# A change to a kernel

A Trainium2 kernel in raw Bass. Each change is traced through the code before it is run; then its result is given, and at the end why.

## The inputs

From the reference program:

~~~python
kernel_name = 'mk_flamingo_gated_d1_seqx_r8_361fb1'
~~~

The reference program's inputs, by name, type and shape:

~~~text
x: float32 [8, 128, 512]
ctx_4096: float32 [8, 128, 512]
mask_BxSxS2_bk0: bool [8, 128, 128]
g_xattn: float32 [1]
g_ffn: float32 [1]
L0_xattn_position_bias: float32 [32, 128, 128]
L0_xattn_ln_weight: float32 [512]
L0_xattn_w_q: float32 [4096, 512]
L0_xattn_w_k: float32 [4096, 512]
L0_xattn_w_v: float32 [4096, 512]
L0_xattn_w_out: float32 [512, 4096]
L0_ffn_W_base: float32 [512, 512]
L0_ffn_b_base: float32 [512]
L0_ffn_W_router: float32 [8, 512]
L0_ffn_A: float32 [8, 16, 512]
L0_ffn_B: float32 [8, 512, 16]
~~~

## The kernel

This version passes the check below. Parts that the changes do not touch are left out, as marked.

~~~python
from contextlib import ExitStack
import concourse.bass as bass
from concourse import mybir
F32 = mybir.dt.float32
F32R = mybir.dt.float32r
U8 = mybir.dt.uint8
U32 = mybir.dt.uint32
ALU = mybir.AluOpType
ACT = mybir.ActivationFunctionType
AX = mybir.AxisListType
P = 128
B = 8
D = 512
DC = D // P
H = 32
HALF = B // 2
W = HALF * P
PAIRS = H // 2
STEPS = 4 * PAIRS
E = 8
R = 16
ER = E * R
EPS = 1e-5
SCALING = 32 / R
MASKED = 1e30
def flamingo_block(nc, x, ctx_t, mask, gates, bias, ln_w, w_qk, w_v, w_o, w_base, w_lora, w_up, b_base, out):
    stack = ExitStack()
    with stack:
        def sb(name, shape, dt=F32):
            return stack.enter_context(nc.sbuf_tensor(name, shape, dt))
        def sem(name):
            return stack.enter_context(nc.semaphore(name))
# ... lines 33 to 38 left out
        v_hi = sb("v_hi", [P, B, 2 * P], F32R)
        v_lo = sb("v_lo", [P, B, 2 * P], F32R)
        at_hi = sb("at_hi", [P, 4, W], F32R)
        at_lo = sb("at_lo", [P, 4, W], F32R)
# ... lines 43 to 47 left out
        wv_hi = sb("wv_hi", [P, DC, 2 * P], F32R)
        wv_lo = sb("wv_lo", [P, DC, 2 * P], F32R)
        wo_hi = sb("wo_hi", [P, 2, D], F32R)
        wo_lo = sb("wo_lo", [P, 2, D], F32R)
        q_hi = sb("q_hi", [P, W], F32R)
        q_lo = sb("q_lo", [P, W], F32R)
        k_hi = sb("k_hi", [P, W], F32R)
        k_lo = sb("k_lo", [P, W], F32R)
        sc = sb("sc", [P, W])
        pr = sb("pr", [P, W])
        pt_hi = sb("pt_hi", [P, W], F32R)
        pt_lo = sb("pt_lo", [P, W], F32R)
        bias_sb = sb("bias_sb", [P, 2, P])
        bm = sb("bm", [P, HALF, P])
        mask8 = sb("mask8", [P, B, P], U8)
        mneg = sb("mneg", [P, B, P])
        allowed = sb("allowed", [P, B])
        ident = sb("ident", [P, P])
# ... lines 66 to 81 left out
        top = sb("top", [P, HALF, 8])
        top_i = sb("top_i", [P, HALF, 8], U32)
        top_f = sb("top_f", [P, HALF, 2])
        tw = sb("tw", [P, HALF, 2])
        hot = sb("hot", [P, 2, HALF, E])
        comb = sb("comb", [P, HALF, E])
        bb = sb("bb", [P, D])
        ps_q, ps_k, ps_s, ps_t, ps_v, ps_a, ps_o0, ps_o1 = [
            stack.enter_context(nc.psum_tensor(f"ps_{n}", [P, W], F32))
            for n in ("q", "k", "s", "t", "v", "a", "o0", "o1")]
        ps_o = [ps_o0, ps_o1]
        ps_x = [[ps_s, ps_t, ps_o0, ps_o1],
                [ps_a, ps_t, ps_o0, ps_o1]]
        ps_x1 = [ps_t, ps_q, ps_s, ps_v, ps_t, ps_o1, ps_t, ps_o1]
        ps_lora = [ps_k, ps_q]
        ps_base = [ps_s, ps_v, ps_a, ps_o0]
        x_in = [sem("x_in0"), sem("x_in1")]
        ctx_in = [sem("ctx_in0"), sem("ctx_in1")]
        mask_in, small_in, bb_in = sem("mask_in"), sem("small_in"), sem("bb_in")
        wqk_in = [sem("wqk_in0"), sem("wqk_in1")]
        wv_in, wo_in, bias_in = sem("wv_in"), sem("wo_in"), sem("bias_in")
        lora_in, base_in, up_in = sem("lora_in"), sem("base_in"), sem("up_in")
# ... lines 104 to 107 left out
        xr_used, xt_hi_ok, xt_lo_ok = sem("xr_used"), sem("xt_hi_ok"), sem("xt_lo_ok")
        ct_hi_ok, ct_lo_ok = sem("ct_hi_ok"), sem("ct_lo_ok")
        wqk_hi_ok = [sem("wqk_hi_ok0"), sem("wqk_hi_ok1")]
        wqk_lo_ok = [sem("wqk_lo_ok0"), sem("wqk_lo_ok1")]
        wv_hi_ok, wv_lo_ok, wo_hi_ok, wo_lo_ok = sem("wv_hi_ok"), sem("wv_lo_ok"), sem("wo_hi_ok"), sem("wo_lo_ok")
        q_ps, k_ps, s_ps, t_ps, v_ps, a_ps, o_ps = [sem(n) for n in ("q_ps", "k_ps", "s_ps", "t_ps", "v_ps", "a_ps", "o_ps")]
        q_hi_ok, q_lo_ok, k_hi_ok, k_lo_ok = [sem(n) for n in ("q_hi_ok", "q_lo_ok", "k_hi_ok", "k_lo_ok")]
        pt_hi_ok, pt_lo_ok, v_hi_ok, v_lo_ok = [sem(n) for n in ("pt_hi_ok", "pt_lo_ok", "v_hi_ok", "v_lo_ok")]
        at_hi_ok, at_lo_ok = sem("at_hi_ok"), sem("at_lo_ok")
        bm_ok, biased, nmax_ok, exp_ok, inv_ok, pr_ok, acc_ok = [
            sem(n) for n in ("bm_ok", "biased", "nmax_ok", "exp_ok", "inv_ok", "pr_ok", "acc_ok")]
        bn1_ok, mv1_ok, rstd1_ok, x1n_ok = [sem(n) for n in ("bn1_ok", "mv1_ok", "rstd1_ok", "x1n_ok")]
        x1t_ps, x1t_hi_ok, x1t_lo_ok = sem("x1t_ps"), sem("x1t_hi_ok"), sem("x1t_lo_ok")
        bg_ok, x1b_ok = sem("bg_ok"), sem("x1b_ok")
        ffn_hi_ok, ffn_lo_ok = sem("ffn_hi_ok"), sem("ffn_lo_ok")
        lora_ps, base_ps, route, lexp_ok, hw_ok = [sem(n) for n in ("lora_ps", "base_ps", "route", "lexp_ok", "hw_ok")]
        hwt_ps, hwt_hi_ok, hwt_lo_ok, y_ps, y_ok = [sem(n) for n in ("hwt_ps", "hwt_hi_ok", "hwt_lo_ok", "y_ps", "y_ok")]
        ctx_raw = res[:, :, :].rearrange("p b d -> p (b d)").rearrange("p (h c n) -> p h c n", h=2, c=DC)
        xr_buf = [sc[:, :], pr[:, :], raw_o[:, 0:D], raw_o[:, D:2 * D]]
        base_hi = wqk_hi[:, :, :].rearrange("p h n -> p (h n)").rearrange("p (c n) -> p c n", c=DC)
        base_lo = wqk_lo[:, :, :].rearrange("p h n -> p (h n)").rearrange("p (c n) -> p c n", c=DC)
        LW = ER + E
        lora_hi = wv_hi[:, :, :].rearrange("p c n -> p (c n)")[:, 0:DC * LW].rearrange("p (c n) -> p c n", c=DC)
        lora_lo = wv_lo[:, :, :].rearrange("p c n -> p (c n)")[:, 0:DC * LW].rearrange("p (c n) -> p c n", c=DC)
        up_hi, up_lo = q_hi, q_lo
        hw = bm
        ROUTE_SHIFTED = 4
        ROUTE_STEPS = 24
        def wqk(w, hp, which, c):
            at = (which * DC + c) * P
            return w[:, hp, at:at + P]
        def three_passes(pe, dst, pairs, first=True, last=True):
            n, total = 0, 3 * len(pairs)
            for (l_hi, l_lo), (r_hi, r_lo) in pairs:
                for a, b in ((l_hi, r_hi), (l_hi, r_lo), (l_lo, r_hi)):
                    mm = pe.matmul(dst, a, b, start=first and n == 0, stop=last and n == total - 1)
                    n += 1
            return mm
        def batches(i):
            return (2 * i, 2 * i + 1)
        block = stack.enter_context(nc.Block())
        @block.sync
        def _(sp):
            sp.dma_start(acc[:, 0:HALF, :], x[:, 0:HALF, :]).then_inc(x_in[0], 16)
            sp.dma_start(raw_v[:, :], w_v[0, :, :]).then_inc(wv_in, 16)
            sp.dma_start(acc[:, HALF:B, :], x[:, HALF:B, :]).then_inc(x_in[1], 16)
            sp.dma_start(raw_qk[:, 0, :], w_qk[0, :, :]).then_inc(wqk_in[0], 16)
            sp.dma_start(raw_qk[:, 1, :], w_qk[1, :, :]).then_inc(wqk_in[1], 16)
            sp.dma_start(mask8[:, :, :], mask).then_inc(mask_in, 16)
            sp.dma_start(bias_sb[:, :, :], bias[0, :, :, :]).then_inc(bias_in, 16)
            sp.dma_start(bb[:, :], b_base).then_inc(bb_in, 16)
            sp.wait_ge(xr_used, B)
            sp.dma_start(raw_o[:, :], w_o[0, :, :]).then_inc(wo_in, 16)
            with sp.Fori(0, PAIRS - 1) as i:
                sp.wait_ge(wv_lo_ok, i + 1)
                sp.dma_start(raw_v[:, :], w_v[i + 1, :, :]).then_inc(wv_in, 16)
                for hp in range(2):
                    sp.wait_ge(wqk_lo_ok[hp], i + 1)
                    sp.dma_start(raw_qk[:, hp, :], w_qk[2 * i + (2 + hp), :, :]).then_inc(wqk_in[hp], 16)
                sp.wait_ge(wo_lo_ok, i + 1)
                sp.dma_start(raw_o[:, :], w_o[i + 1, :, :]).then_inc(wo_in, 16)
                sp.wait_ge(bm_ok, 4 * i + 4)
                sp.dma_start(bias_sb[:, :, :], bias[i + 1, :, :, :]).then_inc(bias_in, 16)
            sp.wait_ge(wv_lo_ok, PAIRS)
            sp.dma_start(raw_v[:, 0:DC * LW], w_lora).then_inc(lora_in, 16)
            sp.wait_ge(wqk_lo_ok[0], PAIRS)
            sp.wait_ge(wqk_lo_ok[1], PAIRS)
            sp.dma_start(raw_qk[:, :, :].rearrange("p h n -> p (h n)"), w_base).then_inc(base_in, 16)
            sp.wait_ge(wo_lo_ok, PAIRS)
            sp.dma_start(raw_o[:, 0:D], w_up).then_inc(up_in, 16)
            for t in range(B):
                sp.wait_ge(y_ok, t + 1)
                sp.dma_start(out[:, t, :], res[:, t, :]).then_inc(stored, 16)
            sp.wait_ge(stored, 16 * B)
        @block.gpsimd
        def _(pool):
            pool.memset(ident[:, :], 0.0).then_inc(ident_zero, 1)
            pool.wait_ge(ident_zero, 1)
            pool.affine_select(out=ident[:, :], in_=ident[:, :], compare_op=ALU.not_equal, fill=1.0,
                               base=0, pattern=[[-1, P]], channel_multiplier=1).then_inc(ident_ok, 1)
            for e in range(E):
                pool.memset(expert[:, e:e + 1], float(e)).then_inc(consts_ok, 1)
            pool.memset(half_pow[:, :, :], -0.5).then_inc(consts_ok, 1)
            pool.wait_ge(consts_ok, E + 1)
            steps = [0]
            def link(op):
                op.then_inc(pool_chain, 1)
                steps[0] += 1
                pool.wait_ge(pool_chain, steps[0])
            for h in range(2):
                own = slice(HALF * h, HALF * h + HALF)
                pool.wait_ge(mv_ok, HALF * h + HALF)
                mean, var = mv[:, own, 0], mv[:, own, 1]
                link(pool.tensor_scalar(scales[:, 0, own], var, EPS, 0.0, ALU.add, ALU.add))
                link(pool.tensor_scalar(scales[:, 1, own], scales[:, 0, own], EPS, 0.0, ALU.mult, ALU.add))
                link(pool.tensor_tensor(scales[:, 1, own], scales[:, 1, own], var, ALU.add))
                link(pool.tensor_tensor(scales[:, :, own], scales[:, :, own], half_pow[:, :, :], ALU.pow))
                link(pool.tensor_tensor(shift[:, own], mean, scales[:, 1, own], ALU.mult))
                pool.tensor_scalar(shift[:, own], shift[:, own], -1.0, 0.0, ALU.mult, ALU.add).then_inc(scales_ok, 1)
            pool.wait_ge(mask_in, 16)
            pool.tensor_scalar(mneg[:, :, :], mask8[:, :, :], -1.0, MASKED, ALU.add, ALU.mult).then_inc(mneg_ok, 1)
            pool.wait_ge(mneg_ok, 1)
            def mask_step(s, j, g):
                if j == 0:
                    pool.wait_ge(bias_in, 16 * g + 16)
                own = slice(HALF * (j // 2), HALF * (j // 2) + HALF)
                head_bias = bias_sb[:, j % 2:j % 2 + 1, :].to_broadcast([P, HALF, P])
                pool.tensor_tensor(bm[:, :, :], head_bias, mneg[:, own, :], ALU.add).then_inc(bm_ok, 1)
            mask_step(0, 0, 0)
            pool.wait_ge(biased, 1)
            mask_step(1, 1, 0)
            with pool.Fori(0, PAIRS - 1) as i:
                for n, (j, g) in enumerate(((2, i), (3, i), (0, i + 1), (1, i + 1))):
                    s = 4 * i + (2 + n)
                    pool.wait_ge(biased, s)
                    mask_step(s, j, g)
            for s in range(STEPS - 2, STEPS):
                pool.wait_ge(biased, s)
                mask_step(s, s % 4, PAIRS - 1)
            for h in range(2):
                own = slice(HALF * h, HALF * h + HALF)
                pool.wait_ge(mv1_ok, HALF * h + HALF)
                link(pool.tensor_scalar(scales[:, 0, own], mv[:, own, 1], EPS, 0.0, ALU.add, ALU.add))
                pool.tensor_tensor(scales[:, 0, own], scales[:, 0, own], half_pow[:, 0, :], ALU.pow).then_inc(rstd1_ok, 1)
                if h == 0:
                    pool.wait_ge(bg_ok, 1)
                pool.wait_ge(x1n_ok, HALF * h + HALF)
                for t in range(HALF * h, HALF * h + HALF):
                    pool.tensor_tensor(acc[:, t, :], acc[:, t, :], bb[:, :], ALU.add).then_inc(x1b_ok, 1)
        @block.scalar
        def _(act):
# ... lines 239 to 242 left out
            def ctx_part(h):
                act.wait_ge(ctx_in[h], 16)
                act.activation(ct_hi[:, :, W * h:W * h + W], ctx_raw[:, h, :, :], ACT.Copy).then_inc(ct_hi_ok, 1)
            def split_wqk(hp, g):
                act.wait_ge(wqk_in[hp], 16 * g + 16)
                act.activation(wqk_hi[:, hp, :], raw_qk[:, hp, :], ACT.Copy).then_inc(wqk_hi_ok[hp], 1)
            def split_wv(g):
                act.wait_ge(wv_in, 16 * g + 16)
                act.activation(wv_hi[:, :, :], raw_v[:, :], ACT.Copy).then_inc(wv_hi_ok, 1)
            def split_wo(g):
                act.wait_ge(wo_in, 16 * g + 16)
                act.activation(wo_hi[:, :, :], raw_o[:, :], ACT.Copy).then_inc(wo_hi_ok, 1)
            def split_q(s):
                act.wait_ge(q_ps, s + 1)
                act.activation(q_hi[:, :], ps_q[:, :], ACT.Copy).then_inc(q_hi_ok, 1)
            def split_k(s):
                act.wait_ge(k_ps, s + 1)
                act.activation(k_hi[:, :], ps_k[:, :], ACT.Copy).then_inc(k_hi_ok, 1)
            def split_v(u, i):
                act.wait_ge(v_ps, u + 1)
                act.activation(v_hi[:, 2 * i:2 * i + 2, :], ps_v[:, :], ACT.Copy).then_inc(v_hi_ok, 1)
            def scale_tokens(h):
                act.wait_ge(scales_ok, h + 1)
                for t in range(HALF * h, HALF * h + HALF):
                    if h == 1:
                        act.wait_ge(xr_used, t - HALF + 1)
                    act.activation(xr_buf[t % HALF], acc[:, t, :], ACT.Identity, bias=shift[:, t:t + 1],
                                   scale=scales[:, 1, t:t + 1]).then_inc(xr_ok, 1)
            def token_hi(h):
                act.wait_ge(xr_used, HALF * h + HALF)
                for c in range(DC):
                    act.activation(xt_hi[:, c, W * h:W * h + W], ps_x[h][c][:, :], ACT.Copy,
                                   scale=lnw[:, c:c + 1]).then_inc(xt_hi_ok, 1)
# ... lines 276 to 290 left out
            def slot(s, j, g, qk=True, v=True):
                if j == 2 and v:
                    act.wait_ge(v_ps, s + 2)
                    split_wv(g + 1)
                act.wait_ge(nmax_ok, s + 1)
                for k in range(HALF):
                    own = slice(P * k, P * k + P)
                    last = act.activation(pr[:, own], sc[:, own], ACT.Exp, bias=nmax[:, k:k + 1], accum_out=sums[:, k:k + 1])
                last.then_inc(exp_ok, 1)
                if qk:
                    split_q(s + 1)
                if j == 2:
                    split_wo(g)
                if qk:
                    split_k(s + 1)
                act.wait_ge(t_ps, s + 1)
                act.activation(pt_hi[:, :], ps_t[:, :], ACT.Copy).then_inc(pt_hi_ok, 1)
                if j >= 2 and v:
                    split_wqk(j - 2, g + 1)
                if v:
                    split_v(s + 2, (j + 2) % 4)
                act.wait_ge(a_ps, s + 1)
                act.activation(at_hi[:, j, :], ps_a[:, :], ACT.Copy).then_inc(at_hi_ok, 1)
            slot(0, 0, 0)
            slot(1, 1, 0)
            with act.Fori(0, PAIRS - 1) as i:
                slot(4 * i + 2, 2, i)
                slot(4 * i + 3, 3, i)
                slot(4 * i + 4, 0, i + 1)
                slot(4 * i + 5, 1, i + 1)
            act.wait_ge(lora_in, 16)
            act.activation(lora_hi, raw_v[:, 0:DC * LW], ACT.Copy).then_inc(ffn_hi_ok, 1)
            slot(STEPS - 2, 2, PAIRS - 1, v=False)
            act.wait_ge(base_in, 16)
            act.activation(base_hi, raw_qk[:, :, :].rearrange("p h n -> p (h n)"), ACT.Copy).then_inc(ffn_hi_ok, 1)
            slot(STEPS - 1, 3, PAIRS - 1, qk=False, v=False)
            act.wait_ge(up_in, 16)
            act.activation(up_hi[:, :], raw_o[:, 0:D], ACT.Copy).then_inc(ffn_hi_ok, 1)
            def x1_hi(h):
                for t in range(HALF * h, HALF * h + HALF):
                    act.wait_ge(x1t_ps, t + 1)
                    act.activation(xt_hi[:, :, P * t:P * t + P], ps_x1[t][:, :], ACT.Copy).then_inc(x1t_hi_ok, 1)
            def router_exp(h):
                act.wait_ge(route, ROUTE_STEPS * h + ROUTE_SHIFTED)
                act.activation(lg[:, :, :], lg[:, :, :], ACT.Exp).then_inc(lexp_ok, 1)
            def hwt_hi(h):
                act.wait_ge(hwt_ps, h + 1)
                act.activation(pt_hi[:, :], ps_t[:, :], ACT.Copy).then_inc(hwt_hi_ok, 1)
            x1_hi(0)
            router_exp(0)
            x1_hi(1)
            hwt_hi(0)
            router_exp(1)
            hwt_hi(1)
        @block.vector
        def _(ve):
            def lo(dst, src, hi):
                return ve.tensor_tensor(dst, src, hi.bitcast(F32), ALU.subtract)
            def moments(batch_range, bn_sem, mv_sem):
                for t in batch_range:
                    ve.bn_stats(stats[:, t, :], acc[:, t, :]).then_inc(bn_sem, 1)
                for t in batch_range:
                    ve.wait_ge(bn_sem, t + 1)
                    ve.bn_aggr(mv[:, t, :], stats[:, t, :]).then_inc(mv_sem, 1)
            def start_sum(h):
                ve.wait_ge(tanh_ok, 1)
                ve.wait_ge(xr_ok, HALF * h + HALF)
                for t in range(HALF * h, HALF * h + HALF):
                    ve.tensor_scalar(res[:, t, :], acc[:, t, :], mv[:, t, 0:1], scales[:, 0, t:t + 1],
                                     ALU.subtract, ALU.mult).then_inc(ln_ok, 1)
                for t in range(HALF * h, HALF * h + HALF):
                    ve.wait_ge(ln_ok, t + 1)
                    ve.scalar_tensor_tensor(acc[:, t, :], res[:, t, :], tg[:, 0:1], acc[:, t, :],
                                            ALU.mult, ALU.add).then_inc(acc_ok, 1)
            def ctx_part(h):
                ve.wait_ge(ct_hi_ok, h + 1)
                lo(ct_lo[:, :, W * h:W * h + W], ctx_raw[:, h, :, :], ct_hi[:, :, W * h:W * h + W]).then_inc(ct_lo_ok, 1)
            def split_wqk(hp, g):
                ve.wait_ge(wqk_hi_ok[hp], g + 1)
                lo(wqk_lo[:, hp, :], raw_qk[:, hp, :], wqk_hi[:, hp, :]).then_inc(wqk_lo_ok[hp], 1)
            def split_wv(g):
                ve.wait_ge(wv_hi_ok, g + 1)
                lo(wv_lo[:, :, :], raw_v[:, :].rearrange("p (c n) -> p c n", c=DC), wv_hi[:, :, :]).then_inc(wv_lo_ok, 1)
            def split_wo(g):
                ve.wait_ge(wo_hi_ok, g + 1)
                lo(wo_lo[:, :, :], raw_o[:, :].rearrange("p (c n) -> p c n", c=2), wo_hi[:, :, :]).then_inc(wo_lo_ok, 1)
            def split_q(s):
                ve.wait_ge(q_hi_ok, s + 1)
                lo(q_lo[:, :], ps_q[:, :], q_hi[:, :]).then_inc(q_lo_ok, 1)
            def split_k(s):
                ve.wait_ge(k_hi_ok, s + 1)
                lo(k_lo[:, :], ps_k[:, :], k_hi[:, :]).then_inc(k_lo_ok, 1)
            def split_v(u, i):
                ve.wait_ge(v_hi_ok, u + 1)
                own = slice(2 * i, 2 * i + 2)
                lo(v_lo[:, own, :], ps_v[:, :].rearrange("p (b n) -> p b n", b=2), v_hi[:, own, :]).then_inc(v_lo_ok, 1)
            def token_lo(h):
                for c in range(DC):
                    ve.wait_ge(xt_hi_ok, DC * h + c + 1)
                    own = slice(W * h, W * h + W)
                    ve.scalar_tensor_tensor(xt_lo[:, c, own], ps_x[h][c][:, :], lnw[:, c:c + 1],
                                            xt_hi[:, c, own].bitcast(F32), ALU.mult, ALU.subtract).then_inc(xt_lo_ok, 1)
            def accumulate(w, i):
                for n, t in enumerate(batches(i)):
                    ve.wait_ge(o_ps, 2 * w + (n + 1))
                    ve.scalar_tensor_tensor(acc[:, t, :], ps_o[n][:, :], tg[:, 0:1], acc[:, t, :],
                                            ALU.mult, ALU.add).then_inc(acc_ok, 1)
# ... lines 398 to 413 left out
            ve.tensor_reduce(allowed[:, :], mask8[:, :, :], AX.X, ALU.max).then_inc(allowed_ok, 1)
            token_lo(1)
            ve.wait_ge(allowed_ok, 1)
            def slot(s, j, g, qk=True, v=True, o=True, while_exp=None, while_pt=None, after_pt=None):
                ve.wait_ge(s_ps, s + 1)
                ve.wait_ge(bm_ok, s + 1)
                ve.tensor_tensor(sc[:, :], ps_s[:, :], bm[:, :, :].rearrange("p b k -> p (b k)"), ALU.add).then_inc(biased, 1)
                ve.wait_ge(biased, s + 1)
                ve.tensor_reduce(nmax[:, :], sc[:, :].rearrange("p (b k) -> p b k", b=HALF), AX.X, ALU.max,
                                 negate=True).then_inc(nmax_ok, 1)
                if j == 2 and v:
                    split_wv(g + 1)
                if while_exp:
                    while_exp()
                ve.wait_ge(exp_ok, s + 1)
                ve.reciprocal(rinv[:, :], sums[:, :]).then_inc(inv_ok, 1)
                ve.wait_ge(inv_ok, s + 1)
                for k in range(HALF):
                    own = slice(P * k, P * k + P)
                    t = HALF * (j // 2) + k
                    last = ve.tensor_scalar(pr[:, own], pr[:, own], rinv[:, k:k + 1], allowed[:, t:t + 1],
                                            ALU.mult, ALU.mult)
                last.then_inc(pr_ok, 1)
                if qk:
                    split_q(s + 1)
                if j == 2:
                    split_wo(g)
                if qk:
                    split_k(s + 1)
                if while_pt:
                    while_pt()
                ve.wait_ge(pt_hi_ok, s + 1)
                lo(pt_lo[:, :], ps_t[:, :], pt_hi[:, :]).then_inc(pt_lo_ok, 1)
                if after_pt:
                    after_pt()
                if j >= 2 and v:
                    split_wqk(j - 2, g + 1)
                if v:
                    split_v(s + 2, (j + 2) % 4)
                ve.wait_ge(at_hi_ok, s + 1)
                lo(at_lo[:, j, :], ps_a[:, :], at_hi[:, j, :]).then_inc(at_lo_ok, 1)
                if o:
                    accumulate(s - 2, (j + 2) % 4)
            slot(0, 0, 0, o=False)
            start_sum(0)
            slot(1, 1, 0, o=False)
            start_sum(1)
# ... lines 461 to 466 left out
            ve.wait_ge(ffn_hi_ok, 1)
            lo(lora_lo, raw_v[:, 0:DC * LW].rearrange("p (c n) -> p c n", c=DC), lora_hi).then_inc(ffn_lo_ok, 1)
            accumulate(STEPS - 3, 1)
            ve.wait_ge(acc_ok, B + 2 * (STEPS - 2))
# ... lines 471 to 473 left out
            def center1(h):
                ve.wait_ge(rstd1_ok, h + 1)
                for t in range(HALF * h, HALF * h + HALF):
                    ve.tensor_scalar(res[:, t, :], acc[:, t, :], mv[:, t, 0:1], scales[:, 0, t:t + 1],
                                     ALU.subtract, ALU.mult).then_inc(x1n_ok, 1)
            def x1_lo(h):
                for t in range(HALF * h, HALF * h + HALF):
                    ve.wait_ge(x1t_hi_ok, t + 1)
                    own = slice(P * t, P * t + P)
                    lo(xt_lo[:, :, own], ps_x1[t][:, :].rearrange("p (c n) -> p c n", c=DC),
                       xt_hi[:, :, own]).then_inc(x1t_lo_ok, 1)
            steps = [0]
            def link(op, wait=True):
                op.then_inc(route, 1)
                steps[0] += 1
                if wait:
                    ve.wait_ge(route, steps[0])
            def spread(ap, n):
                return ap.unsqueeze(2).to_broadcast([P, HALF, n])
# ... lines 493 to 522 left out
                    hidden = ps_lora[n][:, 0:2 * LW].rearrange("p (b n) -> p b n", b=2)[:, :, 0:ER]
                    weight = comb[:, 2 * n:2 * n + 2, :].unsqueeze(3).to_broadcast([P, 2, E, R])
                    ve.tensor_tensor(hw[:, 2 * n:2 * n + 2, :].rearrange("p b (e r) -> p b e r", e=E),
                                     hidden.rearrange("p b (e r) -> p b e r", e=E), weight, ALU.mult).then_inc(hw_ok, 1)
            def hwt_lo(h):
                ve.wait_ge(hwt_hi_ok, h + 1)
                lo(pt_lo[:, :], ps_t[:, :], pt_hi[:, :]).then_inc(hwt_lo_ok, 1)
            def finish(h):
                for t in range(HALF * h, HALF * h + HALF):
                    ve.wait_ge(y_ps, t + 1)
                    ve.wait_ge(x1b_ok, t + 1)
                    ve.scalar_tensor_tensor(res[:, t, :], ps_base[t % 4][:, :], tg[:, 1:2], acc[:, t, :],
                                            ALU.mult, ALU.add).then_inc(y_ok, 1)
            ve.wait_ge(bb_in, 16)
            ve.tensor_scalar(bb[:, :], bb[:, :], tg[:, 1:2], None, ALU.mult).then_inc(bg_ok, 1)
            center1(0)
            ve.wait_ge(ffn_hi_ok, 3)
            lo(base_lo, raw_qk[:, :, :].rearrange("p h n -> p (h n)").rearrange("p (c n) -> p c n", c=DC), base_hi).then_inc(ffn_lo_ok, 1)
            lo(up_lo[:, :], raw_o[:, 0:D], up_hi[:, :]).then_inc(ffn_lo_ok, 1)
            x1_lo(0)
            accumulate(STEPS - 2, 2)
            accumulate(STEPS - 1, 3)
            ve.wait_ge(acc_ok, B + 2 * STEPS)
            moments(range(HALF, B), bn1_ok, mv1_ok)
            routing(0)
# ... lines 548 to 550 left out
            finish(0)
            routing(1)
            hwt_lo(1)
            finish(1)
        @block.tensor
        def _(pe):
            def project(dst, hp, which, token_hi, token_lo, half):
                own = slice(W * half, W * half + W)
                return three_passes(pe, dst, [((wqk(wqk_hi, hp, which, c), wqk(wqk_lo, hp, which, c)),
                                               (token_hi[:, c, own], token_lo[:, c, own])) for c in range(DC)])
            def queries(j):
                project(ps_q[:, :], j % 2, 0, xt_hi, xt_lo, j // 2).then_inc(q_ps, 1)
            def keys(j):
                project(ps_k[:, :], j % 2, 1, ct_hi, ct_lo, j // 2).then_inc(k_ps, 1)
            def values(i):
                for n, t in enumerate(batches(i)):
                    own = slice(P * t, P * t + P)
                    last = three_passes(pe, ps_v[:, 2 * P * n:2 * P * n + 2 * P],
                                        [((ct_hi[:, c, own], ct_lo[:, c, own]), (wv_hi[:, c, :], wv_lo[:, c, :]))
                                         for c in range(DC)])
                last.then_inc(v_ps, 1)
            def output(i):
                for n, t in enumerate(batches(i)):
                    own = slice(P * (t % HALF), P * (t % HALF) + P)
                    first = 2 * (t // HALF)
                    three_passes(pe, ps_o[n][:, :],
                                 [((at_hi[:, first + hp, own], at_lo[:, first + hp, own]),
                                   (wo_hi[:, hp, :], wo_lo[:, hp, :])) for hp in range(2)]).then_inc(o_ps, 1)
            def first_transposes(h):
                for t in range(HALF * h, HALF * h + HALF):
                    pe.wait_ge(xr_ok, t + 1)
                    for c in range(DC):
                        last = pe.transpose(ps_x[h][c][:, P * (t % HALF):P * (t % HALF) + P],
                                            xr_buf[t % HALF][:, P * c:P * c + P], ident[:, :])
                    last.then_inc(xr_used, 1)
            pe.wait_ge(ct_lo_ok, 1)
            pe.wait_ge(wv_lo_ok, 1)
# ... lines 588 to 591 left out
            values(1)
            pe.wait_ge(wqk_lo_ok[0], 1)
            keys(0)
            pe.wait_ge(xt_lo_ok, DC)
            queries(0)
            first_transposes(1)
            def slot(s, j, g, qk=True, v=True, o=True, start=False, before_attention=None):
                nxt, ahead = (j + 1) % 4, (j + 2) % 4
                pe.wait_ge(q_lo_ok, s + 1)
                pe.wait_ge(k_lo_ok, s + 1)
                for k in range(HALF):
                    own = slice(P * k, P * k + P)
                    last = three_passes(pe, ps_s[:, own], [((q_hi[:, own], q_lo[:, own]), (k_hi[:, own], k_lo[:, own]))])
                last.then_inc(s_ps, 1)
                if qk:
                    if nxt < 2:
                        pe.wait_ge(wqk_lo_ok[nxt], (g + 1 if j == 3 else g) + 1)
                    if start and j == 1:
                        pe.wait_ge(ct_lo_ok, 2)
                        pe.wait_ge(xt_lo_ok, 2 * DC)
                    queries(nxt)
                    keys(nxt)
                if start and j == 0:
                    pe.wait_ge(xt_lo_ok, 2 * DC)
                    pe.wait_ge(ct_lo_ok, 2)
                pe.wait_ge(pr_ok, s + 1)
                for k in range(HALF):
                    own = slice(P * k, P * k + P)
                    last = pe.transpose(ps_t[:, own], pr[:, own], ident[:, :])
                last.then_inc(t_ps, 1)
                if v or j == 2:
                    pe.wait_ge(v_lo_ok, s + 2)
                if v:
                    if ahead == 0:
                        pe.wait_ge(wv_lo_ok, g + 2)
                    values(ahead)
                if before_attention:
                    before_attention()
                pe.wait_ge(pt_lo_ok, s + 1)
                pe.wait_ge(at_lo_ok, s)
                for k in range(HALF):
                    own = slice(P * k, P * k + P)
                    t, hp = HALF * (j // 2) + k, j % 2
                    head = slice(P * hp, P * hp + P)
                    last = three_passes(pe, ps_a[:, own], [((v_hi[:, t, head], v_lo[:, t, head]), (pt_hi[:, own], pt_lo[:, own]))])
                last.then_inc(a_ps, 1)
                if o:
                    if ahead == 0:
                        pe.wait_ge(wo_lo_ok, g + 1)
                    pe.wait_ge(acc_ok, B + 2 * s - 4)
                    output(ahead)
            slot(0, 0, 0, o=False, start=True)
            slot(1, 1, 0, o=False, start=True)
            with pe.Fori(0, PAIRS - 1) as i:
                slot(4 * i + 2, 2, i)
                slot(4 * i + 3, 3, i)
                slot(4 * i + 4, 0, i + 1)
                slot(4 * i + 5, 1, i + 1)
            def output_60():
                pe.wait_ge(wo_lo_ok, PAIRS)
                pe.wait_ge(acc_ok, B + 2 * (STEPS - 4))
                output(0)
            slot(STEPS - 2, 2, PAIRS - 1, v=False, o=False, before_attention=output_60)
            pe.wait_ge(acc_ok, B + 2 * (STEPS - 3))
            output(1)
            slot(STEPS - 1, 3, PAIRS - 1, qk=False, v=False, o=False)
            def x1_transposes(h):
                for t in range(HALF * h, HALF * h + HALF):
                    pe.wait_ge(x1n_ok, t + 1)
                    if t >= HALF + 2:
                        pe.wait_ge(x1t_lo_ok, t - 1)
                    for c in range(DC):
                        last = pe.transpose(ps_x1[t][:, P * c:P * c + P], res[:, t, P * c:P * c + P], ident[:, :])
                    last.then_inc(x1t_ps, 1)
            def tokens(t):
                own = slice(P * t, P * t + P)
                return [(xt_hi[:, c, own], xt_lo[:, c, own]) for c in range(DC)]
            def lora(h):
                for t in range(HALF * h, HALF * h + HALF):
                    pe.wait_ge(x1t_lo_ok, t + 1)
                    n = t % HALF
                    mm = three_passes(pe, ps_lora[n // 2][:, LW * (n % 2):LW * (n % 2) + LW],
                                      [(tok, (lora_hi[:, c, :], lora_lo[:, c, :])) for c, tok in enumerate(tokens(t))])
                    if n % 2:
                        mm.then_inc(lora_ps, 1)
            def base(h):
                for t in range(HALF * h, HALF * h + HALF):
                    if h == 1:
                        pe.wait_ge(y_ok, t - 3)
                    mm = three_passes(pe, ps_base[t % 4][:, :],
                                      [(tok, (base_hi[:, c, :], base_lo[:, c, :])) for c, tok in enumerate(tokens(t))],
                                      last=False)
            def hw_transposes(h):
                pe.wait_ge(hw_ok, 2 * h + 2)
                pe.wait_ge(x1t_lo_ok, 2 * HALF)
                if h == 1:
                    pe.wait_ge(hwt_lo_ok, 1)
                for k in range(HALF):
                    last = pe.transpose(ps_t[:, P * k:P * k + P], hw[:, k, :], ident[:, :])
                last.then_inc(hwt_ps, 1)
            def up(h):
                pe.wait_ge(hwt_lo_ok, h + 1)
                for t in range(HALF * h, HALF * h + HALF):
                    own = slice(P * (t % HALF), P * (t % HALF) + P)
                    three_passes(pe, ps_base[t % 4][:, :], [((pt_hi[:, own], pt_lo[:, own]), (up_hi[:, :], up_lo[:, :]))],
                                 first=False).then_inc(y_ps, 1)
            x1_transposes(0)
            pe.wait_ge(at_lo_ok, STEPS)
            pe.wait_ge(acc_ok, B + 2 * (STEPS - 2))
            output(2)
            pe.wait_ge(acc_ok, B + 2 * (STEPS - 1))
            output(3)
            pe.wait_ge(ffn_lo_ok, 3)
            lora(0)
            pe.wait_ge(acc_ok, B + 2 * STEPS)
            base(0)
            x1_transposes(1)
# ... lines 709 to 720 left out
    def chunks(w, n):
        w = a(w)
        return w.reshape(-1, n, DC, P).transpose(0, 3, 2, 1).reshape(-1, P, DC * n)
# ... lines 724 to 739 left out
def kernel(**inputs):
# ... lines 741 to 745 left out
    for name, array in _layouts(**inputs).items():
        array = np.ascontiguousarray(array)
        arrays[f"in_{name}"] = array
        args[name] = nc.dram_tensor(f"in_{name}", array.shape, mybir.dt.from_np(array.dtype), kind="ExternalInput").ap()
    args["out"] = nc.dram_tensor("out_y", (P, B, D), F32, kind="ExternalOutput").ap()
# ... lines 751 to 754 left out
~~~

## The check

Each version is built for the chip and then run in the instruction-level simulator with its race detector on. The run must end, and the outputs must be finite and agree with the reference within bounds. A version can fail by a data race, a semaphore race, a deadlock, NaN or inf, wrong values, a read of memory that it has not written, or a refusal by the build. The simulator fills memory that was never written with NaN and refuses most reads of bytes that still belong to an earlier tile.

## Change 1, to the kernel above

~~~diff
--- before.py
+++ after.py
@@ -51,12 +51,12 @@
         wo_lo = sb("wo_lo", [P, 2, D], F32R)
         q_hi = sb("q_hi", [P, W], F32R)
         q_lo = sb("q_lo", [P, W], F32R)
-        k_hi = sb("k_hi", [P, W], F32R)
-        k_lo = sb("k_lo", [P, W], F32R)
+        k_hl = sb("k_hl", [P, HALF, 2, P], F32R)
         sc = sb("sc", [P, W])
         pr = sb("pr", [P, W])
-        pt_hi = sb("pt_hi", [P, W], F32R)
-        pt_lo = sb("pt_lo", [P, W], F32R)
+        pt_hl = sb("pt_hl", [P, HALF, 2, P], F32R)
+        at_part = sb("at_part", [P, HALF, P])
+        at_full = sb("at_full", [P, HALF, P])
         bias_sb = sb("bias_sb", [P, 2, P])
         bm = sb("bm", [P, HALF, P])
         mask8 = sb("mask8", [P, B, P], U8)
@@ -85,16 +85,17 @@
         tw = sb("tw", [P, HALF, 2])
         hot = sb("hot", [P, 2, HALF, E])
         comb = sb("comb", [P, HALF, E])
-        bb = sb("bb", [P, D])
-        ps_q, ps_k, ps_s, ps_t, ps_v, ps_a, ps_o0, ps_o1 = [
-            stack.enter_context(nc.psum_tensor(f"ps_{n}", [P, W], F32))
-            for n in ("q", "k", "s", "t", "v", "a", "o0", "o1")]
+        ps_q, ps_k, ps_t, ps_v, ps_o0, ps_o1 = [
+            stack.enter_context(nc.psum_tensor(f"ps_{n}", [P, W], F32)) for n in ("q", "k", "t", "v", "o0", "o1")]
+        ps_w = stack.enter_context(nc.psum_tensor("ps_w", [P, HALF, 2, P], F32))
+        ps_w0 = ps_w[:, 0:2, :, :].rearrange("p b h n -> p (b h n)")
+        ps_w1 = ps_w[:, 2:4, :, :].rearrange("p b h n -> p (b h n)")
         ps_o = [ps_o0, ps_o1]
-        ps_x = [[ps_s, ps_t, ps_o0, ps_o1],
-                [ps_a, ps_t, ps_o0, ps_o1]]
-        ps_x1 = [ps_t, ps_q, ps_s, ps_v, ps_t, ps_o1, ps_t, ps_o1]
+        ps_x = [[ps_w0, ps_t, ps_o0, ps_o1],
+                [ps_w1, ps_t, ps_o0, ps_o1]]
+        ps_x1 = [ps_t, ps_q, ps_w0, ps_v, ps_t, ps_o1, ps_t, ps_o1]
         ps_lora = [ps_k, ps_q]
-        ps_base = [ps_s, ps_v, ps_a, ps_o0]
+        ps_base = [ps_w0, ps_v, ps_w1, ps_o0]
         x_in = [sem("x_in0"), sem("x_in1")]
         ctx_in = [sem("ctx_in0"), sem("ctx_in1")]
         mask_in, small_in, bb_in = sem("mask_in"), sem("small_in"), sem("bb_in")
@@ -113,15 +114,16 @@
         q_ps, k_ps, s_ps, t_ps, v_ps, a_ps, o_ps = [sem(n) for n in ("q_ps", "k_ps", "s_ps", "t_ps", "v_ps", "a_ps", "o_ps")]
         q_hi_ok, q_lo_ok, k_hi_ok, k_lo_ok = [sem(n) for n in ("q_hi_ok", "q_lo_ok", "k_hi_ok", "k_lo_ok")]
         pt_hi_ok, pt_lo_ok, v_hi_ok, v_lo_ok = [sem(n) for n in ("pt_hi_ok", "pt_lo_ok", "v_hi_ok", "v_lo_ok")]
-        at_hi_ok, at_lo_ok = sem("at_hi_ok"), sem("at_lo_ok")
-        bm_ok, biased, nmax_ok, exp_ok, inv_ok, pr_ok, acc_ok = [
-            sem(n) for n in ("bm_ok", "biased", "nmax_ok", "exp_ok", "inv_ok", "pr_ok", "acc_ok")]
+        at_part_ok, at_full_ok, at_hi_ok, at_lo_ok = [sem(n) for n in ("at_part_ok", "at_full_ok", "at_hi_ok", "at_lo_ok")]
+        bm_ok, biased, scored, nmax_ok, exp_ok, inv_ok, pr_ok, acc_ok = [
+            sem(n) for n in ("bm_ok", "biased", "scored", "nmax_ok", "exp_ok", "inv_ok", "pr_ok", "acc_ok")]
         bn1_ok, mv1_ok, rstd1_ok, x1n_ok = [sem(n) for n in ("bn1_ok", "mv1_ok", "rstd1_ok", "x1n_ok")]
         x1t_ps, x1t_hi_ok, x1t_lo_ok = sem("x1t_ps"), sem("x1t_hi_ok"), sem("x1t_lo_ok")
         bg_ok, x1b_ok = sem("bg_ok"), sem("x1b_ok")
         ffn_hi_ok, ffn_lo_ok = sem("ffn_hi_ok"), sem("ffn_lo_ok")
         lora_ps, base_ps, route, lexp_ok, hw_ok = [sem(n) for n in ("lora_ps", "base_ps", "route", "lexp_ok", "hw_ok")]
         hwt_ps, hwt_hi_ok, hwt_lo_ok, y_ps, y_ok = [sem(n) for n in ("hwt_ps", "hwt_hi_ok", "hwt_lo_ok", "y_ps", "y_ok")]
+        bb = sc
         ctx_raw = res[:, :, :].rearrange("p b d -> p (b d)").rearrange("p (h c n) -> p h c n", h=2, c=DC)
         xr_buf = [sc[:, :], pr[:, :], raw_o[:, 0:D], raw_o[:, D:2 * D]]
         base_hi = wqk_hi[:, :, :].rearrange("p h n -> p (h n)").rearrange("p (c n) -> p c n", c=DC)
@@ -143,6 +145,8 @@
                     mm = pe.matmul(dst, a, b, start=first and n == 0, stop=last and n == total - 1)
                     n += 1
             return mm
+        def by_batch(bank):
+            return bank[:, :].rearrange("p (b n) -> p b n", b=HALF)
         def batches(i):
             return (2 * i, 2 * i + 1)
         block = stack.enter_context(nc.Block())
@@ -155,7 +159,6 @@
             sp.dma_start(raw_qk[:, 1, :], w_qk[1, :, :]).then_inc(wqk_in[1], 16)
             sp.dma_start(mask8[:, :, :], mask).then_inc(mask_in, 16)
             sp.dma_start(bias_sb[:, :, :], bias[0, :, :, :]).then_inc(bias_in, 16)
-            sp.dma_start(bb[:, :], b_base).then_inc(bb_in, 16)
             sp.wait_ge(xr_used, B)
             sp.dma_start(raw_o[:, :], w_o[0, :, :]).then_inc(wo_in, 16)
             with sp.Fori(0, PAIRS - 1) as i:
@@ -175,6 +178,8 @@
             sp.dma_start(raw_qk[:, :, :].rearrange("p h n -> p (h n)"), w_base).then_inc(base_in, 16)
             sp.wait_ge(wo_lo_ok, PAIRS)
             sp.dma_start(raw_o[:, 0:D], w_up).then_inc(up_in, 16)
+            sp.wait_ge(exp_ok, STEPS)
+            sp.dma_start(bb[:, :], b_base).then_inc(bb_in, 16)
             for t in range(B):
                 sp.wait_ge(y_ok, t + 1)
                 sp.dma_start(out[:, t, :], res[:, t, :]).then_inc(stored, 16)
@@ -213,17 +218,23 @@
                 own = slice(HALF * (j // 2), HALF * (j // 2) + HALF)
                 head_bias = bias_sb[:, j % 2:j % 2 + 1, :].to_broadcast([P, HALF, P])
                 pool.tensor_tensor(bm[:, :, :], head_bias, mneg[:, own, :], ALU.add).then_inc(bm_ok, 1)
+            def slot(s, j, g, following=True):
+                if following:
+                    pool.wait_ge(biased, s + 1)
+                    mask_step(s + 1, (j + 1) % 4, g + 1 if j == 3 else g)
+                pool.wait_ge(at_hi_ok, s + 1)
+                pool.tensor_tensor(at_lo[:, j, :], at_full[:, :, :].rearrange("p b n -> p (b n)"),
+                                   at_hi[:, j, :].bitcast(F32), ALU.subtract).then_inc(at_lo_ok, 1)
             mask_step(0, 0, 0)
-            pool.wait_ge(biased, 1)
-            mask_step(1, 1, 0)
+            slot(0, 0, 0)
+            slot(1, 1, 0)
             with pool.Fori(0, PAIRS - 1) as i:
-                for n, (j, g) in enumerate(((2, i), (3, i), (0, i + 1), (1, i + 1))):
-                    s = 4 * i + (2 + n)
-                    pool.wait_ge(biased, s)
-                    mask_step(s, j, g)
-            for s in range(STEPS - 2, STEPS):
-                pool.wait_ge(biased, s)
-                mask_step(s, s % 4, PAIRS - 1)
+                slot(4 * i + 2, 2, i)
+                slot(4 * i + 3, 3, i)
+                slot(4 * i + 4, 0, i + 1)
+                slot(4 * i + 5, 1, i + 1)
+            slot(STEPS - 2, 2, PAIRS - 1)
+            slot(STEPS - 1, 3, PAIRS - 1, following=False)
             for h in range(2):
                 own = slice(HALF * h, HALF * h + HALF)
                 pool.wait_ge(mv1_ok, HALF * h + HALF)
@@ -257,7 +268,7 @@
                 act.activation(q_hi[:, :], ps_q[:, :], ACT.Copy).then_inc(q_hi_ok, 1)
             def split_k(s):
                 act.wait_ge(k_ps, s + 1)
-                act.activation(k_hi[:, :], ps_k[:, :], ACT.Copy).then_inc(k_hi_ok, 1)
+                act.activation(k_hl[:, :, 0, :], by_batch(ps_k), ACT.Copy).then_inc(k_hi_ok, 1)
             def split_v(u, i):
                 act.wait_ge(v_ps, u + 1)
                 act.activation(v_hi[:, 2 * i:2 * i + 2, :], ps_v[:, :], ACT.Copy).then_inc(v_hi_ok, 1)
@@ -304,13 +315,15 @@
                 if qk:
                     split_k(s + 1)
                 act.wait_ge(t_ps, s + 1)
-                act.activation(pt_hi[:, :], ps_t[:, :], ACT.Copy).then_inc(pt_hi_ok, 1)
+                act.activation(pt_hl[:, :, 0, :], by_batch(ps_t), ACT.Copy).then_inc(pt_hi_ok, 1)
                 if j >= 2 and v:
                     split_wqk(j - 2, g + 1)
                 if v:
                     split_v(s + 2, (j + 2) % 4)
                 act.wait_ge(a_ps, s + 1)
-                act.activation(at_hi[:, j, :], ps_a[:, :], ACT.Copy).then_inc(at_hi_ok, 1)
+                act.activation(at_part[:, :, :], ps_w[:, :, 1, :], ACT.Copy).then_inc(at_part_ok, 1)
+                act.wait_ge(at_full_ok, s + 1)
+                act.activation(at_hi[:, j, :], at_full[:, :, :], ACT.Copy).then_inc(at_hi_ok, 1)
             slot(0, 0, 0)
             slot(1, 1, 0)
             with act.Fori(0, PAIRS - 1) as i:
@@ -335,7 +348,7 @@
                 act.activation(lg[:, :, :], lg[:, :, :], ACT.Exp).then_inc(lexp_ok, 1)
             def hwt_hi(h):
                 act.wait_ge(hwt_ps, h + 1)
-                act.activation(pt_hi[:, :], ps_t[:, :], ACT.Copy).then_inc(hwt_hi_ok, 1)
+                act.activation(pt_hl[:, :, 0, :], by_batch(ps_t), ACT.Copy).then_inc(hwt_hi_ok, 1)
             x1_hi(0)
             router_exp(0)
             x1_hi(1)
@@ -379,7 +392,7 @@
                 lo(q_lo[:, :], ps_q[:, :], q_hi[:, :]).then_inc(q_lo_ok, 1)
             def split_k(s):
                 ve.wait_ge(k_hi_ok, s + 1)
-                lo(k_lo[:, :], ps_k[:, :], k_hi[:, :]).then_inc(k_lo_ok, 1)
+                lo(k_hl[:, :, 1, :], by_batch(ps_k), k_hl[:, :, 0, :]).then_inc(k_lo_ok, 1)
             def split_v(u, i):
                 ve.wait_ge(v_hi_ok, u + 1)
                 own = slice(2 * i, 2 * i + 2)
@@ -417,8 +430,10 @@
             def slot(s, j, g, qk=True, v=True, o=True, while_exp=None, while_pt=None, after_pt=None):
                 ve.wait_ge(s_ps, s + 1)
                 ve.wait_ge(bm_ok, s + 1)
-                ve.tensor_tensor(sc[:, :], ps_s[:, :], bm[:, :, :].rearrange("p b k -> p (b k)"), ALU.add).then_inc(biased, 1)
+                ve.tensor_tensor(by_batch(sc), ps_w[:, :, 1, :], bm[:, :, :], ALU.add).then_inc(biased, 1)
                 ve.wait_ge(biased, s + 1)
+                ve.tensor_tensor(by_batch(sc), ps_w[:, :, 0, :], by_batch(sc), ALU.add).then_inc(scored, 1)
+                ve.wait_ge(scored, s + 1)
                 ve.tensor_reduce(nmax[:, :], sc[:, :].rearrange("p (b k) -> p b k", b=HALF), AX.X, ALU.max,
                                  negate=True).then_inc(nmax_ok, 1)
                 if j == 2 and v:
@@ -443,15 +458,15 @@
                 if while_pt:
                     while_pt()
                 ve.wait_ge(pt_hi_ok, s + 1)
-                lo(pt_lo[:, :], ps_t[:, :], pt_hi[:, :]).then_inc(pt_lo_ok, 1)
+                lo(pt_hl[:, :, 1, :], by_batch(ps_t), pt_hl[:, :, 0, :]).then_inc(pt_lo_ok, 1)
                 if after_pt:
                     after_pt()
                 if j >= 2 and v:
                     split_wqk(j - 2, g + 1)
                 if v:
                     split_v(s + 2, (j + 2) % 4)
-                ve.wait_ge(at_hi_ok, s + 1)
-                lo(at_lo[:, j, :], ps_a[:, :], at_hi[:, j, :]).then_inc(at_lo_ok, 1)
+                ve.wait_ge(at_part_ok, s + 1)
+                ve.tensor_tensor(at_full[:, :, :], ps_w[:, :, 0, :], at_part[:, :, :], ALU.add).then_inc(at_full_ok, 1)
                 if o:
                     accumulate(s - 2, (j + 2) % 4)
             slot(0, 0, 0, o=False)
@@ -526,16 +541,16 @@
                                      hidden.rearrange("p b (e r) -> p b e r", e=E), weight, ALU.mult).then_inc(hw_ok, 1)
             def hwt_lo(h):
                 ve.wait_ge(hwt_hi_ok, h + 1)
-                lo(pt_lo[:, :], ps_t[:, :], pt_hi[:, :]).then_inc(hwt_lo_ok, 1)
+                lo(pt_hl[:, :, 1, :], by_batch(ps_t), pt_hl[:, :, 0, :]).then_inc(hwt_lo_ok, 1)
             def finish(h):
                 for t in range(HALF * h, HALF * h + HALF):
                     ve.wait_ge(y_ps, t + 1)
                     ve.wait_ge(x1b_ok, t + 1)
                     ve.scalar_tensor_tensor(res[:, t, :], ps_base[t % 4][:, :], tg[:, 1:2], acc[:, t, :],
                                             ALU.mult, ALU.add).then_inc(y_ok, 1)
+            center1(0)
             ve.wait_ge(bb_in, 16)
             ve.tensor_scalar(bb[:, :], bb[:, :], tg[:, 1:2], None, ALU.mult).then_inc(bg_ok, 1)
-            center1(0)
             ve.wait_ge(ffn_hi_ok, 3)
             lo(base_lo, raw_qk[:, :, :].rearrange("p h n -> p (h n)").rearrange("p (c n) -> p c n", c=DC), base_hi).then_inc(ffn_lo_ok, 1)
             lo(up_lo[:, :], raw_o[:, 0:D], up_hi[:, :]).then_inc(ffn_lo_ok, 1)
@@ -554,6 +569,9 @@
             finish(1)
         @block.tensor
         def _(pe):
+            def two_loads(pe, k, a_hi, a_lo, b_hl):
+                pe.matmul(ps_w[:, k, :, :], a_hi, b_hl[:, k, :, :], start=True, stop=False)
+                return pe.matmul(ps_w[:, k, 0, :], a_lo, b_hl[:, k, 0, :], start=False, stop=True)
             def project(dst, hp, which, token_hi, token_lo, half):
                 own = slice(W * half, W * half + W)
                 return three_passes(pe, dst, [((wqk(wqk_hi, hp, which, c), wqk(wqk_lo, hp, which, c)),
@@ -595,13 +613,15 @@
             pe.wait_ge(xt_lo_ok, DC)
             queries(0)
             first_transposes(1)
-            def slot(s, j, g, qk=True, v=True, o=True, start=False, before_attention=None):
+            def slot(s, j, g, qk=True, v=True, o=True, start=False, first=False, before_attention=None):
                 nxt, ahead = (j + 1) % 4, (j + 2) % 4
                 pe.wait_ge(q_lo_ok, s + 1)
                 pe.wait_ge(k_lo_ok, s + 1)
+                if not first:
+                    pe.wait_ge(at_full_ok, s)
                 for k in range(HALF):
                     own = slice(P * k, P * k + P)
-                    last = three_passes(pe, ps_s[:, own], [((q_hi[:, own], q_lo[:, own]), (k_hi[:, own], k_lo[:, own]))])
+                    last = two_loads(pe, k, q_hi[:, own], q_lo[:, own], k_hl)
                 last.then_inc(s_ps, 1)
                 if qk:
                     if nxt < 2:
@@ -628,19 +648,20 @@
                 if before_attention:
                     before_attention()
                 pe.wait_ge(pt_lo_ok, s + 1)
-                pe.wait_ge(at_lo_ok, s)
+                if not first:
+                    pe.wait_ge(at_lo_ok, s)
                 for k in range(HALF):
-                    own = slice(P * k, P * k + P)
                     t, hp = HALF * (j // 2) + k, j % 2
                     head = slice(P * hp, P * hp + P)
-                    last = three_passes(pe, ps_a[:, own], [((v_hi[:, t, head], v_lo[:, t, head]), (pt_hi[:, own], pt_lo[:, own]))])
+                    last = two_loads(pe, k, v_hi[:, t, head], v_lo[:, t, head], pt_hl)
                 last.then_inc(a_ps, 1)
                 if o:
                     if ahead == 0:
                         pe.wait_ge(wo_lo_ok, g + 1)
                     pe.wait_ge(acc_ok, B + 2 * s - 4)
                     output(ahead)
-            slot(0, 0, 0, o=False, start=True)
+            pe.wait_ge(xt_lo_ok, DC + 1)
+            slot(0, 0, 0, o=False, start=True, first=True)
             slot(1, 1, 0, o=False, start=True)
             with pe.Fori(0, PAIRS - 1) as i:
                 slot(4 * i + 2, 2, i)
@@ -692,8 +713,8 @@
             def up(h):
                 pe.wait_ge(hwt_lo_ok, h + 1)
                 for t in range(HALF * h, HALF * h + HALF):
-                    own = slice(P * (t % HALF), P * (t % HALF) + P)
-                    three_passes(pe, ps_base[t % 4][:, :], [((pt_hi[:, own], pt_lo[:, own]), (up_hi[:, :], up_lo[:, :]))],
+                    three_passes(pe, ps_base[t % 4][:, :], [((pt_hl[:, t % HALF, 0, :], pt_hl[:, t % HALF, 1, :]),
+                                                             (up_hi[:, :], up_lo[:, :]))],
                                  first=False).then_inc(y_ps, 1)
             x1_transposes(0)
             pe.wait_ge(at_lo_ok, STEPS)
~~~

### Trace

1. Hunks in order.
   - SBUF: `k_hl` and `pt_hl` `[P,4,2,128]` replace `k_hi/k_lo` and `pt_hi/pt_lo`; `at_part` and `at_full` (2 KiB each) are new; `bb` goes.
   - PSUM: `ps_s`, `ps_a` become `ps_w` (4096 B per partition), with views `ps_w0`, `ps_w1`, used in `ps_x`, `ps_x1`, `ps_base`.
   - Semaphores `at_part_ok`, `at_full_ok`, `scored` are added; `bb = sc`; helper `by_batch`.
   - SP: the `b_base` load moves behind `wait_ge(exp_ok, STEPS)`.
   - Pool: a new `slot` does `mask_step(s+1)`, then `at_lo`.
   - ACT: strided hi copies, `at_part`, then `at_hi` from `at_full`.
   - DVE: two adds for the scores, `at_full` in place of `at_lo`, and `center1(0)` before the `bb` scaling.
   - PE: `two_loads`, waits on `at_full_ok`, `first`, `xt_lo_ok, DC + 1`, and `up` from `pt_hl`.

2. PSUM geometry. Six one-bank tensors plus 4 KiB make 8 banks. `ps_w` starts after six whole banks, so k=0,1 lie in bank 6 and k=2,3 in bank 7. `ps_w[:, k, :, :]` is 256 fp32 = 1 KiB, inside one bank. `ps_w0` is `ps_w[:, 0:2]`, exactly 512 columns.

3. Does `start=True` for k=1 damage k=0? The Trainium skill's PSUM page says `first_mm` clears the bits of the whole bank, not the data. Both matmuls of k=0 are issued before k=1 starts, and nothing accumulates onto k=0 later. Within one k, the first matmul sets bits on 256 columns, and `start=False` adds `a_lo*b_hi` into half 0. Half 0 = hi·hi + lo·hi and half 1 = hi·lo: the same three products. Half 1 never sees `stop=True`; that page reports no observable effect of `last_mm` on hardware.

4. Scores. DVE computes `sc = ps_w[:, :, 1, :] + bm`, waits on `biased`, adds `ps_w[:, :, 0, :]`, then waits on `scored` before the reduction. Each instruction has one PSUM input. Masked entries stay near -1e30; an unmasked entry has a mask term of 0. Pool may overwrite `bm` after `biased`, and the second add does not read it.

5. Who orders the shared `ps_w`? Scores of s are read twice before `nmax_ok`, `exp_ok`, `pr_ok`; PE waits `pr_ok, s+1` before attention s. Attention s is read by ACT (`at_part_ok`) and then DVE (`at_full_ok`); scores of s+1 wait `at_full_ok, s+1`. For s=1 that is 1, for s=30 it is 30, for s=63 it is 63. ACT and DVE never read a `ps_w` bank together there, since DVE waits `at_part_ok`.

6. Slot 0 start. `ps_w0` held token half 0 and `ps_w1` half 1, c=0. `pe.wait_ge(xt_lo_ok, DC + 1)` = 5 means DVE has read `ps_x[1][0]`, itself behind `xt_hi_ok` 5, so ACT has read it too. `token_lo(1)` stands before DVE `slot(0)`, and `first_transposes(1)` is already issued by PE. No cycle appears in the printed lines.

7. `at_full` reuse. DVE slot s+1 overwrites it after `at_part_ok, s+2`, which needs `a_ps, s+2`, which PE issues after `at_lo_ok, s+1`. Pool's increment follows its reads and its wait on `at_hi_ok, s+1`, so both readers are finished. `at_part` is overwritten only after `a_ps, s+2`, behind `at_full_ok, s+1`.

8. `at_hi[j]/at_lo[j]`. Output in slot s needs slots s-2 and s-1; PE has waited `at_lo_ok, s`. (That is even s; at odd s the slots are s-3 and s-2.) At s=2, `output(0)` uses j=0,1 with a count of 2. Overwriting j=0 at s=4 follows `a_ps, 5`, after `output(1)` of slot 3; the TensorE page states that matmuls complete in program order.

9. Can Pool stall the ring? Pool slot 3 waits `bias_in, 32` before `at_lo` of 3. SP loads it after `wo_lo_ok, 1` (DVE slot 2) and `bm_ok, 4` (Pool slot 2). Neither needs `at_lo` of 3. `bm` of s+1 is made before `at_lo` of s, so DVE slot s+1 is not held. The last iteration, i=14, ends with slot 61 making mask 62; slot 62 makes 63; slot 63 has `following=False`. That makes 64 masks and 64 `at_lo` increments, matching `at_lo_ok, STEPS`.

10. ACT against DVE in one slot: both reach the `at` part after `split_v`; ACT `at_part`, DVE `at_full`, ACT `at_hi`. The waits alternate without a loop.

11. `k_hl` and `pt_hl`: both halves are written (ACT half 0, DVE half 1) before `k_lo_ok` or `pt_lo_ok` releases PE. The next write of `k_hl` follows `k_ps, s+2`, behind scores s. In the tail, `hwt_hi` and `hwt_lo` fill all four batches, and `up` takes `[:, t % HALF, 0/1, :]`. The lines ordering `up(0)` against `hw_transposes(1)` are partly left out and untouched.

12. `bb = sc`. Exp of slot 63 is the last printed reader of `sc`; DVE's reduction precedes it through `nmax_ok`. SP waits `exp_ok, 64`, then loads; DVE waits `bb_in`, scales, and Pool reads after `bg_ok`. Could the reorder lock? Pool gives `rstd1_ok` before waiting `bg_ok`; DVE `center1(0)` needs only `rstd1_ok, 1`. Routing is partly left out.

13. Tail banks. `x1_transposes(0)` for t=2 writes `ps_w0` after `x1n_ok, 3`. That increment is a later DVE op than `at_full` of slot 63, if slot 63 sits in the left-out lines before `center1`, as the printed sequence requires; the PSUM page calls the VectorE queue strict FIFO. `base(0)` into `ps_w0` follows `x1t_lo_ok, 4` through `lora(0)`; into `ps_w1` it follows `at_lo_ok, STEPS`.

14. Legality and space. Pool touches `at_full`, `at_hi`, `at_lo`, all SBUF. The activation with a 3-D input and 2-D output has equal counts (512). SBUF growth is 4 − 2 = 2 KiB; the exact total needs left-out declarations. The names used suggest roughly 204.5 KiB of large buffers plus small ones, against 208 usable, so some doubt stays.

15. Forecast: no fault survives. The riskiest access is the next score matmul into `ps_w` while attention is being read; `pe.wait_ge(at_full_ok, s)` closes it. Residual risk lies in the space total and the unstopped half 1. The version is expected to pass.

Verdict before the run: it passes the check (chance of passing: 86 in 100).

### Result

The version failed with a data race.

~~~text
RaceCondition: Single-core race (core 0)
READ(at_lo) without proper synchronization with prior op WRITE(at_lo) which is Pool instruction #154, but this READ is only synchronized with Pool instructions through #153.
Prior Instruction I-223 :  PL TensorTensor wait:S[at_hi_ok]>=R[Pool_tmp_218] out=[dt.float32r@at_lo_set+512:[[2048, 128], [1, 512]]] in=[dt.float32@at_full_set:[[512, 128], [1, 512]], dt.float32@at_hi_set+512:[[2048, 128], [1, 512]]] op=AluOpType.subtract  update:S[at_lo_ok]++1
Current Instruction I-1767 :  PE Matmult out=[dt.float32@ps_o0_set:[[512, 128], [1, 512]]] in=[dt.float32r@wo_hi_set+512:[[1024, 128], [1, 512]], dt.float32r@at_lo_set+512:[[2048, 128], [1, 128]]] start_tensor_calc=False stop_tensor_calc=True tile_size=(128, 128) tile_position=(0, 0)  update:S[o_ps]++1
~~~

## Trying a fix

The message sets PE's read of `at_lo_set+512`, the j=1 quarter, against Pool #154, the `at_lo` write inside the loop (I-223); PE is ordered only through #153. Output `ps_o0` with `wo_hi_set+512` fits the hp=1 pass of `output(0)`. In slot 62, `before_attention()` runs `output_60` before `pe.wait_ge(at_lo_ok, s)`, so PE has waited only for 61. Slot 61 writes j=1 as increment 62. Formerly `acc_ok` at `B + 2 * (STEPS - 4)` covered this, because DVE wrote `at_lo` before accumulating. Moving the write to Pool's `slot` removed that order. The repair must supply count 62 before `output(0)`; placing the wait in `output_60` leaves the schedule alone. Other printed outputs already follow sufficient `at_lo_ok` waits.

~~~diff
--- before.py
+++ after.py
@@ -670,4 +670,5 @@
                 slot(4 * i + 5, 1, i + 1)
             def output_60():
+                pe.wait_ge(at_lo_ok, STEPS - 2)
                 pe.wait_ge(wo_lo_ok, PAIRS)
                 pe.wait_ge(acc_ok, B + 2 * (STEPS - 4))
~~~

`STEPS - 2` is 62, exactly the increments of slots 0 to 61, so both quarters read by `output(0)` are complete. Pool's slot 61 needs mask 62 and `at_hi_ok` 62, which rest on PE's attention 61 and not on `output_60`; no cycle arises. No space or semaphore is added. The race stopped the run before the tail finished, so a fault in the reordered `bb` load or the left-out lines could still show. Chance of passing: 90 in 100.

The patched version passed the check.

The run confirms that the added wait cures the race, and no second fault showed; the patched version was not run on a chip. Count 62 is the least that covers both quarters. "leaves the schedule alone" holds for the instruction order only: `output(0)` can no longer overlap Pool's `at_lo` write of slot 61, an overlap that was the fault. No part of the change is given up.

## Why change 1 failed

The deciding rule is in the Trainium skill's architecture page: engines run unsynchronised and only semaphores order them. Before the change, DVE wrote `at_lo` of step 61 ahead of `accumulate(59)`, whose second increment makes `acc_ok` 128, so one wait covered both. A chip could therefore read step 57's bytes or a mix when Pool is late (not run).

The trace in hindsight. Step 8 went wrong: "Output in slot s needs slots s-2 and s-1; PE has waited `at_lo_ok, s`." That holds at even s for `output(ahead)` under `if o:`, which follows the wait; at odd s the slots are s-3 and s-2, which the wait covers too. It was extended without checking to slot 62, where `o=False` and the output runs as a callback. The hand run covered s=2, not the peeled slot. The forecast of step 15, "no fault survives", fell with it.

Three printed facts would have shown it: `before_attention()` stands above `pe.wait_ge(at_lo_ok, s)`; `output_60` has no wait on `at_lo_ok` in the failing version; and the diff moves the writer from DVE to Pool. Step 9 even noted that the next mask precedes `at_lo` in Pool, but used this only against deadlock.

The `ps_w` checks in steps 3 to 6 agree with the printed lines, but they do not bear on this race.

To carry over. When a buffer's writer moves to another engine, list every reader, peeled copies and callbacks included, and recount which wait, direct or through a chain of semaphores, orders each after the new writer. A wait on the old engine's later work no longer covers the write by itself; it does so only if that work is itself ordered after the new writer.
